# A change to a kernel

A Trainium2 kernel in Tile for eight cores. Each change is traced through the code before it is run; then its result is given, and at the end why.

## The reference

~~~python
import numpy as np
import jax
import jax.numpy as jnp
def _softmax(x, axis=-1):
    return jax.nn.softmax(x, axis=axis)
def _gelu(x):
    return jax.nn.gelu(x, approximate=True)
def _silu(x):
    return jax.nn.silu(x)
def _sigmoid(x):
    return jax.nn.sigmoid(x)
def _layernorm(x, axis=-1, eps=1e-05):
    m = jnp.mean(x, axis=axis, keepdims=True)
    v = jnp.var(x, axis=axis, keepdims=True)
    return (x - m) / jnp.sqrt(v + eps)
def _scatter_add(tgt, idx, src, axis=0):
    return tgt.at[idx].add(src)
def _segment_sum(src, seg, n):
    return jax.ops.segment_sum(src, seg, n)
kernel_name = 'mk_prb_d1_jaxref_r8_66ae17'
def setup_float32(seed: int=0):
    np.random.seed(seed)
    _w = jnp.asarray
    def _L0_attn_setup():
        import jax, jax.numpy as jnp
        import numpy as np
        HIDDEN = 256
        HEADS = 16
        HEAD_DIM = HIDDEN // HEADS
        NEG = -10000000000.0
        key = jax.random.key(0)
        k1, k2, k3 = jax.random.split(key, 3)
        x = jax.random.normal(k1, (2, 256, HIDDEN), dtype=jnp.float32)
        w_qkv = jax.random.normal(k2, (HIDDEN, 3 * HIDDEN), dtype=jnp.float32) / np.sqrt(HIDDEN)
        w_out = jax.random.normal(k3, (HIDDEN, HIDDEN), dtype=jnp.float32) / np.sqrt(HIDDEN)
        return {'x': x, 'w_qkv': w_qkv, 'w_out': w_out}
    _L0_attn_in = _L0_attn_setup()
    def _L0_ffn_setup():
        import jax, jax.numpy as jnp
        import numpy as np
        BF16 = jnp.bfloat16
        E4M3 = jnp.float8_e4m3fn
        FEATURES = 256
        HIDDEN = 1024
        B, S = (4, 256)
        def _qdot(x, w, out_dtype=BF16):
            return jnp.dot(x.astype(E4M3), w.astype(E4M3), preferred_element_type=out_dtype)
        key = jax.random.key(0)
        k1, k2, k3 = jax.random.split(key, 3)
        x = jax.random.normal(k1, (B, S, FEATURES), dtype=BF16)
        w_gating = jax.random.normal(k2, (2, FEATURES, HIDDEN), dtype=jnp.float32) / np.sqrt(FEATURES)
        w_linear = jax.random.normal(k3, (HIDDEN, FEATURES), dtype=jnp.float32) / np.sqrt(HIDDEN)
        return {'x': x, 'w_gating': w_gating, 'w_linear': w_linear}
    _L0_ffn_in = _L0_ffn_setup()
    _d = {'L0_attn_x': _L0_attn_in['x'], 'L0_attn_w_qkv': _L0_attn_in['w_qkv'], 'L0_attn_w_out': _L0_attn_in['w_out'], 'L0_ffn_w_gating': _L0_ffn_in['w_gating'], 'L0_ffn_w_linear': _L0_ffn_in['w_linear']}
    _x0 = _d['L0_attn_x']
    _d['L0_attn_x'] = jax.random.normal(jax.random.fold_in(jax.random.key(0), 1), (16, 256, 256), dtype=_x0.dtype)
    del _x0
    return _d
def reference_float32(L0_attn_x, L0_attn_w_qkv, L0_attn_w_out, L0_ffn_w_gating, L0_ffn_w_linear):
    def _L0_attn_ref(x, w_qkv, w_out):
        import jax, jax.numpy as jnp
        import numpy as np
        HIDDEN = 256
        HEADS = 16
        HEAD_DIM = HIDDEN // HEADS
        NEG = -10000000000.0
        b, s, _ = x.shape
        qkv = x @ w_qkv
        qkv = qkv.reshape(b, s, 3, HEADS, HEAD_DIM)
        q, k, v = (qkv[:, :, 0], qkv[:, :, 1], qkv[:, :, 2])
        scale = jnp.sqrt(jnp.float32(HEAD_DIM)).astype(x.dtype)
        q = q / scale
        scores = jnp.einsum('bqhd,bkhd->bhqk', q, k)
        causal_mask = jnp.arange(s)[:, None] >= jnp.arange(s)[None, :]
        scores = jnp.where(causal_mask[None, None], scores, NEG)
        attn = jax.nn.softmax(scores, axis=-1)
        out = jnp.einsum('bhqk,bkhd->bqhd', attn, v).reshape(b, s, HIDDEN)
        return out @ w_out
    def _L0_ffn_ref(x, w_gating, w_linear):
        import jax, jax.numpy as jnp
        import numpy as np
        BF16 = jnp.bfloat16
        E4M3 = jnp.float8_e4m3fn
        FEATURES = 256
        HIDDEN = 1024
        B, S = (4, 256)
        def _qdot(x, w, out_dtype=BF16):
            return jnp.dot(x.astype(E4M3), w.astype(E4M3), preferred_element_type=out_dtype)
        ff_gate = _qdot(x, w_gating[0])
        gate_value = jax.nn.gelu(ff_gate)
        ff1 = _qdot(x, w_gating[1])
        activations = gate_value * ff1
        outputs = _qdot(activations, w_linear)
        return outputs
    x = L0_attn_x
    xn = _layernorm(x, axis=-1)
    x = x + _L0_attn_ref(xn, L0_attn_w_qkv, L0_attn_w_out) + _L0_ffn_ref(xn, L0_ffn_w_gating, L0_ffn_w_linear)
    return x
_drawn_inputs = setup_float32
def setup_float32(seed=0):
    import zlib
    import numpy as np
    out = dict(_drawn_inputs(seed))
    spreads = {}
    factors = {}
    for name, (base, spread) in spreads.items():
        noise = np.random.default_rng([zlib.crc32(name.encode()), seed]).standard_normal(out[name].shape)
        drawn = base * np.exp(spread * noise) if base else spread * noise
        out[name] = jnp.asarray(drawn.astype(out[name].dtype))
    for name, factor in factors.items():
        out[name] = (out[name] * factor).astype(out[name].dtype)
    return out
def setup_inputs():
    return {k: jnp.asarray(v).astype(jnp.bfloat16) for k, v in setup_float32(0).items()}
def reference(**inputs):
    out = reference_float32(**{k: v.astype(jnp.float32) for k, v in inputs.items()})
    return jax.tree.map(lambda v: v.astype(jnp.bfloat16), out)
~~~

## The kernel

This version passes the check below.

~~~python
import contextlib
import math
from concourse import mybir
from concourse.libnrt import (
    PhysicalAddress,
    get_dma_mask_from_physical,
    logical_to_physical_core_id,
)
from concourse.masks import make_identity
ACT = mybir.ActivationFunctionType
ALU = mybir.AluOpType
ENG = mybir.EngineType
BF = mybir.dt.bfloat16
F16 = mybir.dt.float16
F32 = mybir.dt.float32
I16 = mybir.dt.int16
I32 = mybir.dt.int32
GRID = 1.5 * 2.0**30
DOWN, UP = 2.0**-8, 2.0**8
ALL8 = ("core_a", "core_b", "hbm")
def input_shard_spec():
    return {
        "L0_attn_x": (ALL8, None, None),
        "L0_ffn_w_gating": (None, None, ALL8),
        "L0_ffn_w_linear": (ALL8, None),
    }
def kernel(tc, ins, outs):
    nc = tc.nc
    x, w_qkv, w_out = ins["L0_attn_x"], ins["L0_attn_w_qkv"], ins["L0_attn_w_out"]
    w_gat, w_lin = ins["L0_ffn_w_gating"], ins["L0_ffn_w_linear"]
    out = outs[0]
    groups = [list(range(8))]
    def grid(o, i):
        nc.vector.tensor_scalar(out=o, in0=i, scalar1=GRID, scalar2=GRID, op0=ALU.add, op1=ALU.subtract)
    def scale(eng, o, i, s):
        eng.tensor_scalar(out=o, in0=i, scalar1=s, scalar2=None, op0=ALU.mult)
    with contextlib.ExitStack() as es:
        sb = es.enter_context(tc.sbuf_pool(name="sb", bufs=1))
        wk = es.enter_context(tc.sbuf_pool(name="wk", bufs=2))
        ps = es.enter_context(tc.psum_pool(name="ps", bufs=8))
        xs = [sb.tile([128, 2, 256], BF, name=f"xs{b}") for b in range(2)]
        xr = x.rearrange("b (q p) f -> p b q f", p=128)
        nc.sync.dma_start(out=xs[0][:], in_=xr[:, 0])
        nc.scalar.dma_start(out=xs[1][:], in_=xr[:, 1])
        wsh = sb.tile([128, 6, 128], BF, name="wsh")
        wgr = w_gat.rearrange("g (k p) n -> p g k n", p=128)
        wq = sb.tile([128, 2, 768], BF, name="wq")
        nc.sync.dma_start(out=wq[:], in_=w_qkv.rearrange("(k p) n -> p k n", p=128))
        nc.scalar.dma_start(out=wsh[:, 0:2, :], in_=wgr[:, 1])
        nc.sync.dma_start(out=wsh[:, 2:4, :], in_=wgr[:, 0])
        nc.sync.dma_start(out=wsh[:, 4:6, :], in_=w_lin.rearrange("p (a n) -> p a n", a=2))
        wo = sb.tile([128, 2, 256], BF, name="wo")
        nc.sync.dma_start(out=wo[:], in_=w_out.rearrange("(k p) n -> p k n", p=128))
        es.enter_context(tc.manual_schedule(engines={ENG.PE, ENG.DVE, ENG.Activation, ENG.Pool}))
        nc.scalar.preload_act_table_set("natural_log_exp_and_others")
        epst = sb.tile([128, 1], F32, name="epst")
        nc.vector.memset(epst[:], 1e-5)
        lnd = sb.tile([128, 1], F32, name="lnd")
        nc.vector.memset(lnd[:], math.log(DOWN))
        warm = sb.tile([128, 512], BF, name="warm")
        nc.vector.memset(warm[:], 0.0)
        pidx = sb.tile([128, 1], I32, name="pidx")
        nc.gpsimd.iota(pidx[:], pattern=[[0, 1]], base=0, channel_multiplier=1)
        podd = sb.tile([128, 1], I32, name="podd")
        nc.vector.tensor_scalar(out=podd[:], in0=pidx[:], scalar1=4, scalar2=1,
                                op0=ALU.logical_shift_right, op1=ALU.bitwise_and)
        ident16 = sb.tile([128, 128], F16, name="ident16")
        make_identity(nc, ident16[:])
        mh = [sb.tile([128, 1], F32, name=f"mh{i}") for i in range(2)]
        nc.vector.tensor_copy(out=mh[1][:], in_=podd[:])
        nc.vector.tensor_scalar(out=mh[0][:], in0=mh[1][:], scalar1=-1.0, scalar2=1.0, op0=ALU.mult, op1=ALU.add)
        va = [sb.tile([128, 2, 16, 18], BF, name=f"va{b}") for b in range(2)]
        for b in range(2):
            nc.gpsimd.memset(va[b][:, :, :, 16:18], DOWN)
        ident = sb.tile([128, 128], BF, name="ident")
        nc.gpsimd.tensor_copy(out=ident[:], in_=ident16[:])
        ones = sb.tile([128, 1], BF, name="ones")
        nc.vector.memset(ones[:], 1.0)
        w1 = sb.tile([128, 8, 2, 128], F16, name="w1")
        w2 = sb.tile([128, 8, 4, 128], F16, name="w2")
        land = [sb.tile([128, 8, 256], BF, name=f"land{t}") for t in range(4)]
        res = [sb.tile([128, 256], BF, name=f"res{t}") for t in range(4)]
        cc = es.enter_context(
            tc.collective(replica_groups=groups, shared_outs=[w1[:], w2[:]] + [e[:] for e in land], sems=6)
        )
        def heat(n, w=512):
            pw = ps.tile([128, 512], F32, name="pw", tag="s")
            for _ in range(n):
                nc.tensor.matmul(out=pw[:, 0:w], lhsT=warm[:, 0:128], rhs=warm[:, 0:w], start=True, stop=True)
        xh = [sb.tile([128, 2, 256], F16, name=f"xh{b}") for b in range(2)]
        xnT = [sb.tile([128, 2, 256], F16, name=f"xnT{b}") for b in range(2)]
        xq = [sb.tile([128, 2, 256], F16, name=f"xq{b}") for b in range(2)]
        qT = {(i, b, j): sb.tile([128, 256], BF, name=f"qT{i}{b}{j}") for i in range(2) for b in range(2) for j in range(2)}
        kT = {(b, j): sb.tile([128, 256], BF, name=f"kT{b}{j}") for b in range(2) for j in range(2)}
        mvs = {}
        pts = {}
        def stats(b):
            st = wk.tile([128, 2, 6], F32, name="st")
            mv = wk.tile([128, 2, 2], F32, name="mv")
            rs = wk.tile([128, 2], F32, name="rs")
            for q in range(2):
                nc.vector.bn_stats(out=st[:, q, :], in_=xs[b][:, q, :])
            mvs[b] = (st, mv, rs)
        def moments(b):
            st, mv, rs = mvs[b]
            for q in range(2):
                nc.vector.bn_aggr(out=mv[:, q, :], in_=st[:, q, :])
            nc.scalar.activation(out=rs[:], in_=mv[:, :, 1], func=ACT.Ln, bias=epst[:], scale=1.0)
            nc.scalar.activation(out=rs[:], in_=rs[:], func=ACT.Exp, scale=-0.5, bias=lnd[:])
        def norm(b):
            _, mv, rs = mvs[b]
            for q in range(2):
                nc.vector.tensor_scalar(out=xh[b][:, q, :], in0=xs[b][:, q, :], scalar1=mv[:, q, 0:1],
                                        scalar2=rs[:, q : q + 1], op0=ALU.subtract, op1=ALU.mult)
        def flip(b):
            pts[b] = ps.tile([128, 2, 256], F16, name="pt", tag="s")
            for q in range(2):
                for k in range(2):
                    nc.tensor.transpose(out=pts[b][:, k, q * 128 : (q + 1) * 128],
                                        in_=xh[b][:, q, k * 128 : (k + 1) * 128], identity=ident16[:])
        def qk(b, j, split=False):
            pqk = [ps.tile([128, 2, 256], F32, name="pqk", tag="s") for _ in range(1 + split)]
            pqk = [t[:, i, :] for i, t in zip(range(2), (pqk[0], pqk[-1]))]
            for i, c in enumerate((256, 0)):
                for k in range(2):
                    nc.tensor.matmul(out=pqk[i], lhsT=wq[:, k, c + 128 * j : c + 128 * j + 128],
                                     rhs=xnT[b][:, k, :], start=(k == 0), stop=(k == 1))
            return pqk
        def qmask(eng, i, b, j, pqk):
            if eng is nc.scalar:
                eng.activation(out=qT[i, b, j][:], in_=pqk[1], func=ACT.Copy, scale=mh[i][:])
            else:
                eng.tensor_scalar(out=qT[i, b, j][:], in0=pqk[1], scalar1=mh[i][:], scalar2=None, op0=ALU.mult)
        def kcopy(b, j, pqk):
            nc.vector.tensor_copy(out=kT[b, j][:], in_=pqk[0])
        def vproj(b):
            pv = ps.tile([128, 2, 256], F32, name="pv", tag="s")
            for u in range(2):
                for k in range(2):
                    nc.tensor.matmul(out=pv[:, u, :], lhsT=xnT[b][:, k, u * 128 : (u + 1) * 128],
                                     rhs=wq[:, k, 512:768], start=(k == 0), stop=(k == 1))
            return pv
        def vcopy(b, pv):
            nc.vector.tensor_copy(out=va[b][:, :, :, 0:16], in_=pv[:].rearrange("p u (h d) -> p u h d", h=16))
        ff1 = [sb.tile([128, 8, 256], BF, name=f"ff1{b}") for b in range(2)]
        attn = [sb.tile([128, 2, 16, 16], BF, name=f"attn{b}") for b in range(2)]
        rsum = sb.tile([128, 2, 2, 16], F32, name="rsum")
        Pt = {}
        mask = dict(compare_op=ALU.is_ge, fill=0.0, base=0, channel_multiplier=-1)
        def scores(b, d):
            P = Pt[b, d] = wk.tile([128, 4, 512], BF, name="P", bufs=6)
            s = [ps.tile([128, 512], F32, name="s", tag="s") for _ in range(4)]
            w = 256 if d < 2 else 128
            parts = [(j, h) for j in ((d,) if d < 2 else (0, 1)) for h in range(2)]
            for n, (j, h) in enumerate(parts):
                for r in range(4):
                    rr = slice(32 * r, 32 * r + 32)
                    nc.tensor.matmul(out=s[r][:, n * w : (n + 1) * w], lhsT=kT[b, j][rr, 256 - w : 384 - w],
                                     rhs=qT[h, b, j][rr, 256 - w : 256], start=True, stop=True)
            for r in range(4):
                nc.scalar.activation(out=P[:, r, :], in_=s[r][:], func=ACT.Exp, scale=0.25 * UP * UP)
                if r % 2:
                    m = P[:, r - 1 : r + 1, :].rearrange("p r (n q) -> p (r n) q", q=w)[:, :, 0:128]
                    nc.gpsimd.affine_select(out=m, in_=m, pattern=[[0, 1024 // w], [1, 128]], **mask)
        def weighted(b, j):
            O = ps.tile([128, 2, 8, 17], F32, name="O", tag="s")
            for r in range(4):
                for h in range(2):
                    g = 2 * r + h
                    hd = 8 * j + g
                    nc.tensor.matmul(out=O[:, 0, g, :], lhsT=Pt[b, j][:, r, h * 256 : h * 256 + 128],
                                     rhs=va[b][:, 0, hd, 0:17], start=True, stop=True)
                    nc.tensor.matmul(out=O[:, 1, g, :], lhsT=Pt[b, j][:, r, h * 256 + 128 : h * 256 + 256],
                                     rhs=va[b][:, 0, hd, 0:17], start=True, stop=False)
                    c = (2 * j + h) * 128
                    nc.tensor.matmul(out=O[:, 1, g, :], lhsT=Pt[b, 2][:, r, c : c + 128],
                                     rhs=va[b][:, 1, hd, 0:17], start=False, stop=True)
            rl = rsum[:, b, :, 8 * j : 8 * j + 8]
            nc.vector.reciprocal(out=rl, in_=O[:, :, :, 16])
            nc.vector.tensor_tensor(out=attn[b][:, :, 8 * j : 8 * j + 8, :], in0=O[:, :, :, 0:16],
                                    in1=rl.unsqueeze(3).broadcast_to([128, 2, 8, 16]), op=ALU.mult)
        def up(b, m2):
            pf = ps.tile([128, 2, 256], F32, name="pf", tag="s")
            for i in range(2):
                for k in range(2):
                    nc.tensor.matmul(out=pf[:, i, :], lhsT=w1[:, 2 * m2 + i, k, :], rhs=xq[b][:, k, :],
                                     start=(k == 0), stop=(k == 1))
            scale(nc.vector, ff1[b][:, 2 * m2 : 2 * m2 + 2, :], pf[:], UP)
        act = [[sb.tile([128, 4, 128], F16, name=f"act{t}{h}") for h in range(2)] for t in range(4)]
        gl = {}
        def gate(t, h):
            pf = ps.tile([128, 4, 128], F32, name="pg", tag="s")
            for i in range(4):
                for k in range(2):
                    nc.tensor.matmul(out=pf[:, i, :], lhsT=w2[:, 4 * h + i, k, :],
                                     rhs=xq[t // 2][:, k, (t % 2) * 128 : (t % 2) * 128 + 128],
                                     start=(k == 0), stop=(k == 1))
            g = gl[t, h] = wk.tile([128, 4, 128], BF, name="g", bufs=8)
            nc.scalar.activation(out=g[:], in_=pf[:], func=ACT.Gelu_apprx_tanh, scale=UP * UP)
        def glu(t):
            for h in range(2):
                nc.vector.tensor_tensor(out=act[t][h][:], in0=gl[t, h][:],
                                        in1=ff1[t // 2][:, 4 * h : 4 * h + 4, (t % 2) * 128 : (t % 2) * 128 + 128],
                                        op=ALU.mult)
            for h in range(2):
                grid(act[t][h][:].bitcast(I16), act[t][h][:].bitcast(I16))
        wos = sb.tile([128, 2, 256], BF, name="wos")
        attnT = [sb.tile([128, 2, 256], BF, name=f"attnT{b}") for b in range(2)]
        pt2 = {}
        def turn(b, evac=True):
            pt = pt2[b] = ps.tile([128, 2, 256], BF, name="pt2", tag="s")
            for k in range(2):
                for q in range(2):
                    nc.tensor.transpose(out=pt[:, k, q * 128 : (q + 1) * 128],
                                        in_=attn[b][:, q, 8 * k : 8 * k + 8, :].rearrange("p h d -> p (h d)"),
                                        identity=ident[:])
            if evac:
                turned(b)
        def turned(b):
            nc.vector.tensor_copy(out=attnT[b][:], in_=pt2[b][:])
        py = {}
        def outproj(t):
            py[t] = ps.tile([128, 256], F32, name="py", tag="s")
            for k in range(2):
                nc.tensor.matmul(out=py[t][:], lhsT=attnT[t // 2][:, k, (t % 2) * 128 : (t % 2) * 128 + 128],
                                 rhs=wos[:, k, :], start=(k == 0), stop=False)
        def down(t):
            for m in range(8):
                nc.tensor.matmul(out=py[t][:], lhsT=act[t][m // 4][:, m % 4, :],
                                 rhs=w2[:, m, 2:4, :].rearrange("p a n -> p (a n)"), start=False, stop=(m == 7))
        def finish(t):
            nc.vector.scalar_tensor_tensor(out=res[t][:], in0=py[t][:], scalar=UP * UP, in1=xs[t // 2][:, t % 2, :],
                                           op0=ALU.mult, op1=ALU.add)
        okm = sb.tile([128, 64], BF, name="okm")
        count = sb.tile([1, 1], I32, name="count")
        def check():
            r = rsum[:].rearrange("p b t h -> p (b t h)")
            scale_ok = dict(out=okm[:], in0=r)
            nc.vector.tensor_scalar(scalar1=1e-30, scalar2=None, op0=ALU.is_ge, **scale_ok)
            nc.vector.scalar_tensor_tensor(scalar=1e30, in1=okm[:], op0=ALU.is_le, op1=ALU.mult, **scale_ok)
        def tally():
            pc = ps.tile([1, 64], F32, name="pc", tag="s")
            nc.tensor.matmul(out=pc[:], lhsT=ones[:], rhs=okm[:], start=True, stop=True)
            return pc
        def tallied(pc):
            with nc.allow_low_precision(reason="a count of at most 8192 is exact"):
                nc.vector.tensor_reduce(out=count[:], in_=pc[:], axis=mybir.AxisListType.X, op=ALU.add)
        hm = sb.tile([128, 4], F32, name="hm")
        def guarded(b, j, h):
            q = wk.tile([128, 4, 256], BF, name="gq")
            nc.vector.tensor_tensor(out=q[:], in0=qT[h, b, j][:].unsqueeze(1).broadcast_to([128, 4, 256]),
                                    in1=hm[:].unsqueeze(2).broadcast_to([128, 4, 256]), op=ALU.mult)
            s = [ps.tile([128, n, 512 // n], F32, name="gs", tag="s") for n in (2, 2, 4)]
            for i in range(2):
                nc.tensor.matmul(out=s[i][:], lhsT=kT[b, j][:, 0:128], rhs=q[:, 2 * i : 2 * i + 2, :],
                                 start=True, stop=True)
            nc.tensor.matmul(out=s[2][:], lhsT=kT[b, j][:, 128:256], rhs=q[:, :, 128:256], start=True, stop=True)
            def causal(lo, hi):
                for m in (lo[:, :, 0:128], hi):
                    nc.gpsimd.affine_select(out=m, in_=m, pattern=[[0, 4], [1, 128]], compare_op=ALU.is_ge, fill=-1e30,
                                            base=0, channel_multiplier=-1)
            lo = wk.tile([128, 4, 256], F32, name="glo")
            hi = wk.tile([128, 4, 128], F32, name="ghi")
            for i in range(2):
                nc.scalar.activation(out=lo[:, 2 * i : 2 * i + 2, :], in_=s[i][:], func=ACT.Copy)
            nc.scalar.activation(out=hi[:], in_=s[2][:], func=ACT.Copy)
            causal(lo, hi[:])
            nc.vector.tensor_tensor(out=lo[:, :, 128:256], in0=lo[:, :, 128:256], in1=hi[:], op=ALU.max)
            tr = wk.tile([128, 32, 32], F32, name="gtr")
            nc.vector.transpose(out=tr[:].rearrange("p c k -> p (c k)"), in_=lo[:].rearrange("p r q -> p (r q)"))
            m1 = wk.tile([128, 32], F32, name="gm1")
            nc.vector.tensor_reduce(out=m1[:], in_=tr[:], axis=mybir.AxisListType.X, op=ALU.max)
            m4 = wk.tile([32, 4, 32], F32, name="gm4")
            for a in range(4):
                nc.vector.tensor_copy(out=m4[:, a, :], in_=m1[32 * a : 32 * a + 32, :])
            mx = wk.tile([32, 32], F32, name="gmx")
            nc.vector.tensor_reduce(out=mx[:], in_=m4[:].rearrange("p a c -> p c a"), axis=mybir.AxisListType.X,
                                    op=ALU.max)
            mb = wk.tile([32, 32, 32], F32, name="gmb")
            nc.vector.tensor_copy(out=mb[:], in_=mx[:].unsqueeze(2).broadcast_to([32, 32, 32]))
            mt = wk.tile([128, 4, 256], F32, name="gmt")
            nc.vector.transpose(out=mt[0:32].rearrange("p r q -> p (r q)"), in_=mb[:].rearrange("p c k -> p (c k)"))
            for a in range(1, 4):
                nc.vector.tensor_copy(out=mt[32 * a : 32 * a + 32], in_=mt[0:32])
            dl = wk.tile([128, 4, 256], F32, name="gdl")
            dh = wk.tile([128, 4, 128], F32, name="gdh")
            for i in range(2):
                nc.vector.tensor_tensor(out=dl[:, 2 * i : 2 * i + 2, :], in0=s[i][:], in1=mt[:, 2 * i : 2 * i + 2, :],
                                        op=ALU.subtract)
            nc.vector.tensor_tensor(out=dh[:], in0=s[2][:], in1=mt[:, :, 128:256], op=ALU.subtract)
            causal(dl, dh[:])
            pl = wk.tile([128, 4, 256], BF, name="gpl")
            ph = wk.tile([128, 4, 128], BF, name="gph")
            nc.scalar.activation(out=pl[:], in_=dl[:], func=ACT.Exp, scale=0.25 * UP * UP)
            nc.scalar.activation(out=ph[:], in_=dh[:], func=ACT.Exp, scale=0.25 * UP * UP)
            O = ps.tile([128, 2, 4, 17], F32, name="go", tag="s")
            for r in range(4):
                hd = 8 * j + 2 * r + h
                for u in range(2):
                    nc.tensor.matmul(out=O[:, u, r, :], lhsT=pl[:, r, u * 128 : (u + 1) * 128],
                                     rhs=va[b][:, 0, hd, 0:17], start=True, stop=u == 0)
                nc.tensor.matmul(out=O[:, 1, r, :], lhsT=ph[:, r, :], rhs=va[b][:, 1, hd, 0:17],
                                 start=False, stop=True)
            rl = wk.tile([128, 2, 4], F32, name="grl")
            nc.vector.reciprocal(out=rl[:], in_=O[:, :, :, 16])
            nc.vector.tensor_tensor(
                out=attn[b][:, :, 8 * j : 8 * j + 8, :].rearrange("p u (r h) d -> p u r h d", h=2)[:, :, :, h, :],
                in0=O[:, :, :, 0:16], in1=rl[:].unsqueeze(3).broadcast_to([128, 2, 4, 16]), op=ALU.mult)
        wh = [sb.tile([128, n, 128], F16, name=f"wh{i}") for i, n in enumerate((2, 4))]
        def share(i, w):
            grid(wh[i][:].bitcast(I16), wh[i][:].bitcast(I16))
            cc.remote_dma_broadcast_einops(w[:], wh[i][:], remote_sem=cc.sems[i], repeat="R p a n -> S p R a n")
        heat(8)
        stats(0)
        moments(0)
        stats(1)
        moments(1)
        norm(0)
        flip(0)
        heat(2)
        norm(1)
        for i in range(2):
            nc.scalar.activation(out=wh[i][:], in_=wsh[:, 2 * i : 2 + 4 * i, :], func=ACT.Copy, scale=DOWN)
        nc.vector.tensor_copy(out=xnT[0][:], in_=pts[0][:])
        p00 = qk(0, 0, split=True)
        share(0, w1)
        flip(1)
        p01 = qk(0, 1)
        kcopy(0, 0, p00)
        qmask(nc.scalar, 0, 0, 0, p00)
        qmask(nc.scalar, 1, 0, 0, p00)
        nc.vector.tensor_copy(out=xnT[1][:], in_=pts[1][:])
        share(1, w2)
        cc.wait_inc(cc.sems[0], 16, acquire=[w1[:]])
        cc.wait_inc(cc.sems[1], 16, acquire=[w2[:]])
        scores(0, 0)
        p10 = qk(1, 0)
        heat(1)
        kcopy(0, 1, p01)
        qmask(nc.vector, 0, 0, 1, p01)
        qmask(nc.vector, 1, 0, 1, p01)
        scores(0, 2)
        grid(xq[0][:].bitcast(I16), xnT[0][:].bitcast(I16))
        kcopy(1, 0, p10)
        qmask(nc.vector, 0, 1, 0, p10)
        qmask(nc.vector, 1, 1, 0, p10)
        up(0, 0)
        pv0 = vproj(0)
        up(0, 1)
        scores(0, 1)
        vcopy(0, pv0)
        p11 = qk(1, 1)
        pv1 = vproj(1)
        kcopy(1, 1, p11)
        qmask(nc.vector, 0, 1, 1, p11)
        qmask(nc.vector, 1, 1, 1, p11)
        grid(xq[1][:].bitcast(I16), xnT[1][:].bitcast(I16))
        vcopy(1, pv1)
        scores(1, 0)
        up(0, 2)
        up(0, 3)
        weighted(0, 0)
        scores(1, 2)
        up(1, 0)
        weighted(0, 1)
        scale(nc.vector, wos[:], wo[:], DOWN * DOWN)
        up(1, 1)
        scores(1, 1)
        turn(0)
        up(1, 2)
        up(1, 3)
        gate(0, 0)
        gate(0, 1)
        weighted(1, 0)
        gate(1, 0)
        gate(1, 1)
        glu(0)
        weighted(1, 1)
        gate(2, 0)
        gate(2, 1)
        check()
        outproj(0)
        pc = tally()
        down(0)
        glu(1)
        tallied(pc)
        finish(0)
        gate(3, 0)
        gate(3, 1)
        safe = nc.values_load(count[0:1, 0:1], engines=(ENG.Pool, ENG.Activation, ENG.PE, ENG.DVE),
                              min_val=0, max_val=8192)
        with tc.If(safe < 8192, preferred_fallthrough_block=True):
            nc.vector.tensor_reduce(out=hm[:], in_=ident[:].rearrange("p (r d) -> p r d", r=4),
                                    axis=mybir.AxisListType.X, op=ALU.add)
            for b in range(2):
                for j in range(2):
                    for h in range(2):
                        guarded(b, j, h)
            turn(0)
            outproj(0)
            down(0)
            finish(0)
        turn(1, evac=False)
        outproj(1)
        down(1)
        glu(2)
        turned(1)
        outproj(2)
        down(2)
        glu(3)
        finish(1)
        outproj(3)
        finish(2)
        down(3)
        finish(3)
        outr = out.rearrange("(r b) (q p) f -> p r (b q) f", r=8, p=128)
        for arm in tc.SwitchCoreId([ENG.Pool, ENG.SP]):
            rank = arm.logical % 8
            root = logical_to_physical_core_id(arm.logical - rank, arm.node_id_4)
            if rank:
                pa = PhysicalAddress.from_phys(root, node_id=arm.node_id_4)
                dm = get_dma_mask_from_physical(arm.pa.phys, root)
                for t in range(4):
                    cc.remote_dma(land[t][:, rank, :], res[t][:], remote_sem=cc.sems[2 + t],
                                  pid=pa.pnc, routing_id=pa.rid, dma_engine_mask=dm)
            else:
                cc.wait_entry_barrier(synchronizes=[land[0][:]])
                n = 0
                for r in range(1, 8):
                    src = logical_to_physical_core_id(arm.logical + r, arm.node_id_4)
                    n += get_dma_mask_from_physical(src, root).bit_count()
                for t in range(4):
                    nc.sync.dma_start(out=outr[:, 0, t, :], in_=res[t][:])
                    cc.wait_inc(cc.sems[2 + t], n, acquire=[land[t][:]])
                    nc.sync.dma_start(out=outr[:, 1:8, t, :], in_=land[t][:, 1:8, :])
~~~

## The check

Each version is built for the chip and then run in the instruction-level simulator with its race detector on. The run must end, and the outputs must be finite and agree with the reference within bounds. A version can fail by a data race, a semaphore race, a deadlock, NaN or inf, wrong values, a read of memory that it has not written, or a refusal by the build. The simulator fills memory that was never written with NaN and refuses most reads of bytes that still belong to an earlier tile. Tile gives a tile its slot at its first write; tiles of one tag take their slots in the order in which the code first writes them, while other ready work may be reordered; a deadlock over slots is found when the kernel is built. The race detector takes semaphore waits and drains, with what follows from them, as order. Queue order serves between TensorE's matmuls and transposes, except in the row-tile case below; on another engine it does not order a compute instruction's write after an earlier compute instruction's read, whatever the distance. It also counts as data races, when nothing orders them, two engines on one PSUM bank and 32-partition quadrant, reads included; two matmuls from different row tiles of one tiling mode into one bank and quadrant; and two Pool instructions in which different Q7 cores both read or both write the same 16 partitions, the cores being counted from each operand's start partition. A wait on an engine's compute instruction covers its earlier compute instructions. Most reads of SBUF or PSUM bytes last written under another tensor's name are refused, padding included.

## Change 1, to the kernel above

~~~diff
--- before.py
+++ after.py
@@ -158,7 +158,7 @@
                     nc.tensor.matmul(out=s[r][:, n * w : (n + 1) * w], lhsT=kT[b, j][rr, 256 - w : 384 - w],
                                      rhs=qT[h, b, j][rr, 256 - w : 256], start=True, stop=True)
             for r in range(4):
-                nc.scalar.activation(out=P[:, r, :], in_=s[r][:], func=ACT.Exp, scale=0.25 * UP * UP)
+                nc.scalar.activation(out=P[:, r, :], in_=s[r][:], func=ACT.Exp, scale=0.08 * UP * UP)
                 if r % 2:
                     m = P[:, r - 1 : r + 1, :].rearrange("p r (n q) -> p (r n) q", q=w)[:, :, 0:128]
                     nc.gpsimd.affine_select(out=m, in_=m, pattern=[[0, 1024 // w], [1, 128]], **mask)
@@ -389,7 +389,7 @@
         gate(3, 1)
         safe = nc.values_load(count[0:1, 0:1], engines=(ENG.Pool, ENG.Activation, ENG.PE, ENG.DVE),
                               min_val=0, max_val=8192)
-        with tc.If(safe < 8192, preferred_fallthrough_block=True):
+        with tc.If(safe <= 8192, preferred_fallthrough_block=True):
             nc.vector.tensor_reduce(out=hm[:], in_=ident[:].rearrange("p (r d) -> p r d", r=4),
                                     axis=mybir.AxisListType.X, op=ALU.add)
             for b in range(2):
~~~

### Trace

1. The diff, hunk by hunk.
 - Hunk 1, in `scores`: the Exp scale goes from `0.25 * UP * UP` to `0.08 * UP * UP`. It touches the values in `P` (tag P, bufs 6). Shapes, banks and semaphores stay the same.
 - Hunk 2: the `tc.If` condition goes from `safe < 8192` to `safe <= 8192`. It touches whether the guarded block runs: `hm`, the `g*` tags of `wk`, `attn`, `pt2`, `attnT[0]`, `py[0]` and `res[0]`.

2. What `count` holds. `okm` is [128, 64], each element 1 where `rsum` lies within [1e-30, 1e30]. `tally` sums over 128 partitions and `tallied` sums 64 columns, so the maximum is 8192. `values_load` declares max_val=8192. Hence `safe <= 8192` is true for every value and the guarded block always runs. Whether the builder folds this into an unconditional block does not matter to the values.

3. Does the block overwrite everything the wrong scale reached? With scale 0.08, `weighted` writes softmax at a flattened temperature into `attn[b][:, :, 8j:8j+8, :]` for all b, j. `guarded(b, j, h)` writes `attn[b]` heads 8j + 2r + h, r = 0..3. For j=0, h=0 the heads are 0, 2, 4, 6; for h=1 they are 1, 3, 5, 7; for j=1 they are 8 to 15. Over b, j, h all 16 heads of both batches are rewritten, both u halves included. So no flattened value stays in `attn`.

4. Is `guarded` itself at the right scale? Its lines read `scale=0.25 * UP * UP` for both `pl` and `ph`, unchanged. 0.25 is 1/sqrt(16), and UP*UP undoes DOWN on q and k. The subtraction of the maximum `mt` precedes the scale and cancels in the ratio.

5. Does `guarded` pick the right head? `hm` reduces the identity as [128, 4, 32] over d, giving 1 where partition p lies in block r. `q[:, r, :]` is `qT[h,b,j]` masked to rows 32r..32r+31, and `qT` carries `mh[h]`, which keeps one 16-row half. Contraction over 128 partitions against `kT[b,j]` yields head 8j+2r+h. `s[0]`, `s[1]` are [128, 2, 256] fp32, one bank each; `s[2]` is [128, 4, 128], one bank.

6. Is the maximum right? `lo` takes all 256 queries for keys 0..127, with its first 128 queries masked causally at -1e30; queries 128..255 take the max with `hi`. The 32x32 block transpose of [128, 1024] puts, in partition block a, row k, column 32c+i the value at key 32a+i, query 32c+k. Reducing the last 32 gives `m1[32a+k, c]`. `m4` gathers a, `mx` reduces it, `mb` broadcasts, and transpose returns `mt[i, 32c+k] = mx[k, c]`. Copies fill the other three quadrants. All of `mt` is written before its reads. Masked `dl` is -1e30; times 16384 is -1.6e34, finite in fp32, and Exp gives 0. The query's own key is included, so the sum is at least about exp(0)·DOWN.

7. After the heads, `turn(0)`, `outproj(0)`, `down(0)`, `finish(0)` redo tile 0: `py[0]` is a new tile with start at k=0, and `res[0]` is rewritten. Tiles 1 to 3 are produced after the block: `turn(1)` reads the new `attn[1]`, `outproj(1)` reads the new `attnT[0]`, `finish(1)` and the rest follow. `res[0]` is sent only in the SwitchCoreId arms at the end. So all four tiles carry exact softmax.

8. Can the pre-block work break? With scale 0.08 the exponents shrink, so sums stay finite and `count` is 8192. The `act[0]` and `w2` reads of the repeated `down(0)` are still valid, since `glu(0)` wrote `act[0]` and nothing overwrites it.

9. Slots. Tag "s" has 8 banks. Each `guarded` takes 3 for `gs` and 1 for `go`. Open tiles from outside: `py[0]` was read by `finish(0)` before, and the gates were evacuated. No tile of tag "s" stays open across the If. `pt2[1]` comes later. The block was already built inside the If, so allocation is unchanged.

10. Races in the block now executed. Tile derives semaphores from accesses. Vector, Scalar and Pool pass `lo`, `dl` through tracked tiles. Inside `causal`, two Pool `affine_select` calls act on different tiles from partition 0, so each core keeps its own 16 partitions. `nc.scalar` and `nc.vector` both read `s[i]`, a PSUM bank pair that Tile's bank tracking serializes. The matmuls are full 128-row, no row tiles. `m4` copies read `m1` at 32a, single input, starts 0/32/64/96. The two-input ops start at partition 0. GpSimd touches only SBUF.

11. Does Exp after Gelu in the block find its table? The Trainium skill's ScalarE page says a load is normally put before every activation that needs one; after the block Activation has no further work except none, since `gate(3, 1)` precedes it.

12. Weighing: the fast path is spoiled, but its results are wholly replaced by the always-taken guarded path at 0.25. The riskiest access is the reuse of `attn`, closed by step 3's head list. A residual risk is a hidden fault in the rarely run block. The forecast is a pass, slower.

Verdict before the run: it passes the check (chance of passing: 83 in 100).

### Result

The version passed the check.

## Why change 1 passed

A near version produced NaN or inf:

~~~text
concourse.bass_interp.WorkerFailure: Worker process crashed during simulation: 1 (exit code 1), 2 (exit code 1), 3 (exit code 1), 4 (exit code 1), 5 (exit code 1), 6 (exit code 1), 7 (exit code 1), 8 (exit code 1)
Worker 1 raised bass_rust.NonfiniteError: dt.float32@s_266_set:[[512, 128], [1, 512]]_acted has 8775 nonfinite elements, 13.38958740234375%
(The other workers' errors are in this exception's `raised`, and on stderr.)
~~~

From that version to this one:

~~~diff
--- before.py
+++ after.py
@@ -159,5 +159,5 @@
                                      rhs=qT[h, b, j][rr, 256 - w : 256], start=True, stop=True)
             for r in range(4):
-                nc.scalar.activation(out=P[:, r, :], in_=s[r][:], func=ACT.Exp, scale=20 * UP * UP)
+                nc.scalar.activation(out=P[:, r, :], in_=s[r][:], func=ACT.Exp, scale=0.08 * UP * UP)
                 if r % 2:
                     m = P[:, r - 1 : r + 1, :].rearrange("p r (n q) -> p (r n) q", q=w)[:, :, 0:128]
~~~

The place most likely to break is the unguarded Exp in `scores`, which now runs at a wrong scale. Its results are replaced, but it still has to stay finite: the message shows the simulator stopping at an activation with nonfinite elements, before any later overwrite could help.

`s` holds q·k times DOWN·DOWN, since `bias=lnd[:]` puts DOWN into the normalised x, and `UP * UP` undoes it. In fp32 Exp overflows above about 88.7. With `scale=20 * UP * UP` a raw q·k above about 4.4 overflows; with 0.08 it takes about 1109, with the original 0.25 about 355. The near message reports 8775 of the 512 by 128 elements, 13.39 %, on a tile named `s`; likely an early `scores` tile, though the message does not name the call. That is about the share of a spread of 4 (16 unit terms) lying above 4.4.

The wrong temperature then reaches `attn`, but `count` cannot exceed 64·128 = 8192, so `safe <= 8192` always holds. `guarded` rewrites all 16 heads of both batches at `scale=0.25 * UP * UP` on differences from the maximum, and the block repeats `turn(0)`, `outproj(0)`, `down(0)`, `finish(0)`. Tiles 1 to 3 and all sends of `res` follow it. These rules come from the code and the message.

On a chip. No chip run of this version is shown, and a pass in the simulator leaves that open.

The trace in hindsight. The forecast was right. Step 3 decided it, with steps 2, 4 and 7: the block always runs, rewrites every head and redoes tile 0.

Step 6: "The query's own key is included, so the sum is at least about exp(0)·DOWN" reaches a true bound but skips a link: the query's own key only makes the causal set non-empty, and the exp(0) term comes from the key holding the causal maximum, not necessarily the query's own.

Step 10: "`s[i]`, a PSUM bank pair" is false: each `s[i]` is 512 fp32, one bank.

Step 8 asserted finiteness without a margin; the overflow limit of about 1109 in raw q·k supports it. Step 12's "slower" is not run. The pass settles the doubt about a hidden fault in the rarely taken block, in the simulator.

To carry over. When a wrong value in a fast path is later overwritten by an always-taken fallback, check that the fallback covers every element before its use or repeats the steps that used it, and that the fast path's Exp still stays below fp32 overflow on the way.
